# A change to a kernel

A Trainium2 kernel in Tile. Each change is traced through the code before it is run; then its result is given, and at the end why.

## The inputs

From the reference program:

~~~python
kernel_name = 'mk_decoder_postln_d2_seqx_r4_229e72'
~~~

The reference program's inputs, by name, type and shape:

~~~text
x: float32 [4, 512, 256]
ctx_1024: float32 [4, 1601, 256]
fside_1xSxS2_0: float32 [1, 512, 1601]
mask_BxS2_if1: int32 [4, 1601]
L0_attn_theta_K: float32 [256, 256]
L0_attn_theta_V: float32 [256, 256]
L0_attn_theta_Q: float32 [256, 256]
L0_attn_W0: float32 [256, 256]
L0_attn_b0: float32 [256]
L0_xattn_W1: float32 [256, 256]
L0_xattn_b1: float32 [256]
L0_xattn_W2: float32 [256, 256]
L0_xattn_b2: float32 [256]
L0_ffn_Wr: float32 [256, 8]
L0_ffn_br: float32 [8]
L0_ffn_Wi: float32 [8, 256, 1024]
L0_ffn_bi: float32 [8, 1024]
L0_ffn_Wg: float32 [8, 256, 1024]
L0_ffn_bg: float32 [8, 1024]
L0_ffn_Wo: float32 [8, 1024, 256]
L0_ffn_bo: float32 [8, 256]
L0_ffn_gamma: float32 [8, 256]
L0_ffn_beta: float32 [8, 256]
L1_attn_w_qkv: float32 [768, 256]
L1_attn_w_out: float32 [256, 256]
L1_xattn_Wq: float32 [256, 256]
L1_xattn_bq: float32 [256]
L1_xattn_Wk: float32 [256, 256]
L1_xattn_bk: float32 [256]
L1_xattn_Wv: float32 [256, 256]
L1_xattn_bv: float32 [256]
L1_xattn_Wo: float32 [256, 256]
L1_xattn_bo: float32 [256]
L1_ffn_ln_gamma: float32 [256]
L1_ffn_ln_beta: float32 [256]
L1_ffn_fc1_q: int32 [256, 1024]
L1_ffn_fc1_scales: float32 [2, 1024]
L1_ffn_fc1_bias: float32 [1024]
L1_ffn_fc2_q: int32 [1024, 256]
L1_ffn_fc2_scales: float32 [8, 256]
L1_ffn_fc2_bias: float32 [256]
~~~

## The kernel

This version passes the check below. Parts that the changes do not touch are left out, as marked.

~~~python
import math
from contextlib import ExitStack, contextmanager
import concourse.bass as bass
import concourse.tile as tile
from concourse import mybir
from concourse.masks import make_identity
from concourse._compat import with_exitstack
F32 = mybir.dt.float32
I32 = mybir.dt.int32
BF16 = mybir.dt.bfloat16
AF = mybir.ActivationFunctionType
ALU = mybir.AluOpType
AX = mybir.AxisListType
PSUM = bass.MemoryType.PSUM
P = 128
B, S, D = 4, 512, 256
S2 = 1601
NT = S // P
NKT = (S2 + P - 1) // P
KLAST = S2 - (NKT - 1) * P
E, FF = 8, 1024
NF = FF // P
NH, HD = 16, 16
# ... lines 24 to 29 left out
def kn_of(kt):
    return P if kt < NKT - 1 else KLAST
@with_exitstack
def decoder(ctx: ExitStack, tc: tile.TileContext, a: dict, out: bass.AP):
# ... lines 34 to 38 left out
    def psum_stage(n, pairs=3):
        with tc.tile_pool(name=f"psA{n}", bufs=pairs, space=PSUM) as pa:
            with tc.tile_pool(name=f"psB{n}", bufs=8 - 2 * pairs, space=PSUM) as pb:
# ... lines 42 to 45 left out
    def bank():
        return psum["B"].tile([P, 512], F32, tag="bank", name="bank")
# ... lines 48 to 59 left out
    def weight(pool, name):
        src = a[name]
        t = pool.tile([P, 2, src.shape[1]], F32, tag=name, name=name)
        nc.sync.dma_start(t, src.rearrange("(c p) n -> p c n", p=P))
        return t
# ... lines 65 to 88 left out
    def normalize(dst, r):
        mv = moments(r)
        rs = rstd_of(mv, eps5)
        for t in range(NT):
            nc.vector.tensor_scalar(
                dst[:, t, :], r[:, t, :], mv[:, t, 0:1], rs[:, t : t + 1], ALU.subtract, ALU.mult
# ... lines 95 to 145 left out
        ps = wide()
# ... lines 147 to 153 left out
    def to_xT(b):
        nc.scalar.copy(xT[b], transposed(x[b]))
    def mm(ps, terms):
        n = len(terms)
        for i, (l, r) in enumerate(terms):
            nc.tensor.matmul(ps, l, r, start=(i == 0), stop=(i == n - 1))
    ph2in = ExitStack()
    p2in = ph2in.enter_context(tc.tile_pool(name="p2in", bufs=1))
    with (
        psum_stage(2, 2),
        tc.tile_pool(name="p1w", bufs=1) as p1w,
        tc.tile_pool(name="p1", bufs=2) as p1,
        ExitStack() as ordered,
    ):
        thK = weight(p1w, "thKT")
        thQ = weight(p1w, "thQT")
        thV = weight(p1w, "thVT")
        thKr = weight(p1w, "thK")
        w0T = weight(p1w, "w0T")
# ... lines 173 to 176 left out
        ps = wide()
        for c in range(2):
            mm(ps[:, c, :D], [(thKr[:, e, c * P : (c + 1) * P], w0T[:, e, :]) for e in range(2)])
        nc.vector.tensor_tensor(merged, ps[:, :, :D], thV, ALU.subtract)
        b0b = p1w.tile([P, D], F32, tag="b0b", name="b0b")
        ps = bank()
        mm(ps[:, :D], [(ones, b0)])
        nc.vector.tensor_copy(b0b, ps[:, :D])
        w1 = weight(p2in, "w1")
        w2T = weight(p2in, "w2T")
        b1 = column(p2in, "b1")
        b2 = column(p2in, "b2")
        fs = p2in.tile([P, NT, S2], F32, tag="fs", name="fs")
        nc.sync.dma_start(fs, a["fside"].rearrange("o (t p) k -> p (o t) k", p=P))
        def load_ctxT(pool, b):
            t = pool.tile([P, 2, S2], F32, tag="ctxT", name="ctxT")
            nc.sync.dma_start(t, a["ctxT"][b].rearrange("(c p) k -> p c k", p=P))
            return t
        KHALF = (NKT + 1) // 2
        def load_ctx(b):
            ta = p2in.tile([P, KHALF, D], F32, tag="ctxa", name="ctxa")
            nc.sync.dma_start(ta, a["ctx"][b, : KHALF * P].rearrange("(t p) d -> p t d", p=P))
            tb = p2in.tile([P, NKT - KHALF, D], F32, tag="ctxb", name="ctxb")
            n = (NKT - 1) * P
            nc.sync.dma_start(
                tb[:, : NKT - 1 - KHALF, :],
                a["ctx"][b, KHALF * P : n].rearrange("(t p) d -> p t d", p=P),
            )
            nc.sync.dma_start(tb[:KLAST, NKT - 1 - KHALF, :], a["ctx"][b, n:])
            return [ta[:, k, :] for k in range(KHALF)] + [tb[:, k, :] for k in range(NKT - KHALF)]
        ctx_first = (load_ctxT(p2in, 0), load_ctx(0))
        ROWS = E * B * S
        xs = tc.dram_tile((ROWS, D), F32, name="xs")
# ... lines 210 to 217 left out
        def ttt(b):
# ... lines 219 to 221 left out
            for n, w in (("kT", thK), ("qT", thQ)):
                ps = wide()
                for o in range(2):
                    mm(ps[:, o, :], [(w[:, c, o * P : (o + 1) * P], xT[b][:, c, :]) for c in range(2)])
                t = p1.tile([P, 2, S], F32, tag=n, name=n)
                nc.scalar.copy(t, ps)
                kq.append(t)
# ... lines 229 to 233 left out
            for i in range(NT):
# ... lines 235 to 237 left out
                for w, t in enumerate((kT, qT)):
                    mm(ps[:, w, n], [(kT[:, c, blk], t[:, c, n]) for c in range(2)])
# ... lines 240 to 247 left out
            for l in range(1, NLEV):
                pt = bank()
# ... lines 250 to 252 left out
                nc.scalar.copy(back, pt.rearrange("p (j q) -> p j q", q=P))
                pa = bank()
                for j in range(NT):
                    mm(pa[:, j * P : (j + 1) * P], [(dg[:, j, :], inv[:, j, :])])
# ... lines 257 to 261 left out
                pc = bank()
                for j in range(NT):
                    mm(pc[:, j * P : (j + 1) * P], [(back[:, j, :], mid[:, j, :])])
# ... lines 265 to 269 left out
            def out_of(j):
                ps = bank()
                mm(
# ... lines 273 to 277 left out
            for j in range(NT):
                blk = slice(j * P, (j + 1) * P)
                ps = bank()
                mm(
# ... lines 282 to 289 left out
                ps = bank()
                mm(ps[:, :D], [(inv[:, j, :], rs[:, j, :])])
                nc.scalar.copy(z[:, j, :], ps[:, :D])
# ... lines 293 to 299 left out
        while going:
# ... lines 301 to 304 left out
            if waiting and len(going) < 2 and turn >= 7:
                going.append(ttt(waiting.pop(0)))
# ... lines 307 to 313 left out
    BLK = 2 * P
    NDYN = 2 * B * S // BLK - 1
    ys = tc.dram_tile(((E + NDYN) * BLK, D), F32, name="ys")
    def load_expert(e, names, pool):
        ts = []
        for name in names:
# ... lines 320 to 322 left out
            else:
                nc.gpsimd.indirect_dma_start(
                    t, None, a[name], bass.IndirectOffsetOnAxis(ap=e, axis=0)
                )
            ts.append(t)
# ... lines 328 to 331 left out
    wr = weight(prt, "Wr")
# ... lines 333 to 335 left out
    before = prt.tile([P, P], F32, tag="before", name="before")
# ... lines 337 to 373 left out
    def route(b):
        ps = bank()
        pl = ps[:, : NT * E].rearrange("p (t e) -> p t e", e=E)
        for t in range(NT):
            blk = slice(t * P, (t + 1) * P)
            mm(pl[:, t, :], [(xT[b][:, c, blk], wr[:, c, :]) for c in range(2)] + [(ones, br)])
# ... lines 380 to 413 left out
        ps = bank()
        pr = ps[:, : NT * E]
        mm(
# ... lines 417 to 426 left out
        for other, dst in ((pr.rearrange("p (t e) -> p t e", e=E), ranks), (i8, eks)):
# ... lines 428 to 430 left out
            nc.vector.tensor_reduce(
                dst[:, mine], own.rearrange("p k t e -> p (k t) e"), AX.X, ALU.add
            )
        rows = rsm.tile([P, 2 * NT], I32, tag="rows", name="rows")
        placed.append(rows)
        nc.vector.scalar_tensor_tensor(
            out=rows, in0=eks[:, mine], scalar=float(B * S), in1=ranks[:, mine], op0=ALU.mult, op1=ALU.add
        )
        picks.append(ws)
    placed = []
    def scatter(b, done=lambda inst: None):
        rows = placed[b]
        for t in range(NT):
            for k in range(2):
                done(
                    nc.gpsimd.indirect_dma_start(
                        xs, bass.IndirectOffsetOnAxis(ap=rows[:, k * NT + t : k * NT + t + 1], axis=0), x[b][:, t, :], None
                    )
                )
    def blocks_left():
        ps = bank()
        mm(ps[:, :E], [(full, carry)])
        n = prt.tile([P, E], F32, tag="n", name="n")
        nc.vector.tensor_copy(n, ps[:, :E])
        more = prt.tile([P, E, E - 1], F32, tag="more", name="more")
        nc.vector.tensor_tensor(
            more,
            n[:, :, None].to_broadcast([P, E, E - 1]),
            fields["more"][:, None, :].to_broadcast([P, E, E - 1]),
            ALU.is_gt,
        )
        nb = prt.tile([P, E], F32, tag="nb", name="nb")
        nc.vector.tensor_reduce(nb, more, AX.X, ALU.add)
        upto = prt.tile([P, E, E], F32, tag="upto", name="upto")
        nc.vector.tensor_tensor(
            upto,
            nb[:, None, :].to_broadcast([P, E, E]),
            fields["upto"].rearrange("p (e f) -> p e f", f=E),
            ALU.mult,
        )
        cum = prt.tile([P, E], F32, tag="cum", name="cum")
        nc.vector.tensor_reduce(cum, upto, AX.X, ALU.add)
        past = prt.tile([P, NDYN, E], F32, tag="past", name="past")
        nc.vector.tensor_tensor(
            past,
            cum[:, None, :].to_broadcast([P, NDYN, E]),
            fields["dyn"][:, :, None].to_broadcast([P, NDYN, E]),
            ALU.is_le,
        )
        ei = prt.tile([P, NDYN], F32, tag="ei", name="ei")
        nc.vector.tensor_reduce(ei, past, AX.X, ALU.add)
        nc.vector.tensor_tensor(past, past, nb[:, None, :].to_broadcast([P, NDYN, E]), ALU.mult)
        j = prt.tile([P, NDYN], F32, tag="j", name="j")
        nc.vector.tensor_reduce(j, past, AX.X, ALU.add)
        nc.vector.tensor_tensor(j, fields["dyn"], j, ALU.subtract)
        nc.vector.tensor_scalar(j, j, 1.0, float(E - 1), ALU.add, ALU.min)
        nc.vector.tensor_scalar(ei, ei, float(E - 1), None, ALU.min)
        wf = prt.tile([P, NDYN], F32, tag="wf", name="wf")
        nc.vector.tensor_scalar(wf, ei, float(P), fields["p"][:, 0:1], ALU.mult, ALU.add)
        xf = prt.tile([P, NDYN], F32, tag="xf", name="xf")
        nc.vector.tensor_scalar(xf, j, float(BLK), None, ALU.mult)
        nc.vector.scalar_tensor_tensor(
            out=xf, in0=ei, scalar=float(B * S), in1=xf, op0=ALU.mult, op1=ALU.add
        )
        wrow = prt.tile([P, NDYN], I32, tag="wrow", name="wrow")
        nc.vector.tensor_copy(wrow, wf)
        xrow = prt.tile([P, 2, NDYN], I32, tag="xrow", name="xrow")
        for h in range(2):
            nc.vector.tensor_scalar(xrow[:, h, :], xf, fields["p"][:, h : h + 1], None, ALU.add)
        nc.vector.tensor_tensor(cum, cum, nb, ALU.subtract)
        sc = prt.tile([P, NCH, E], F32, tag="sc", name="sc")
        nc.vector.tensor_tensor(sc, sels, cum[:, None, :].to_broadcast([P, NCH, E]), ALU.mult)
        yf = prt.tile([P, NCH], F32, tag="yf", name="yf")
        nc.vector.tensor_reduce(yf, sc, AX.X, ALU.add)
        nc.vector.tensor_tensor(yf, yf, eks, ALU.subtract)
        nc.vector.tensor_scalar(yf, yf, float(E - 1), float(BLK), ALU.add, ALU.mult)
        far = prt.tile([P, NCH], F32, tag="far", name="far")
        nc.vector.tensor_scalar(far, ranks, float(BLK), None, ALU.is_ge)
        nc.vector.tensor_tensor(yf, yf, far, ALU.mult)
        nc.vector.tensor_tensor(yf, yf, ranks, ALU.add)
        nc.vector.scalar_tensor_tensor(
# ... lines 512 to 517 stand in the diff
        gram = p2.tile([P, 2, D], F32, tag="gram", name="gram", bufs=1)
        side = p2.tile([P, 2], F32, tag="side", name="side", bufs=1)
        ps = wide()
        for o in range(2):
            mm(ps[:, o, :D], [(w2T[:, h, o * P : (o + 1) * P], w1[:, h, :]) for h in range(2)])
        nc.vector.tensor_copy(wT, ps[:, :, :D])
        ps = bank()
        for o in range(2):
            mm(ps[:, o : o + 1], [(w2T[:, h, o * P : (o + 1) * P], b1[:, h : h + 1]) for h in range(2)])
        nc.vector.tensor_tensor(b21, ps[:, :2], b2, ALU.add)
        ps = wide()
        for c in range(2):
            mm(ps[:, c, :D], [(wT[:, o, c * P : (c + 1) * P], wT[:, o, :]) for o in range(2)])
        nc.vector.tensor_copy(gram, ps[:, :, :D])
        ps = bank()
        for c in range(2):
            mm(ps[:, c : c + 1], [(wT[:, o, c * P : (c + 1) * P], b21[:, o : o + 1]) for o in range(2)])
        nc.vector.tensor_copy(side, ps[:, :2])
        QSCALE = 1.0 / math.sqrt(D)
        parts = ((0, 1024), (1024, S2 - 1024))
        steps = [(b, t) for b in range(B) for t in range(NT)]
        ctxTs, ctxns = {0: ctx_first[0]}, {0: ctx_first[1]}
        qs, scs, sums, pTs, rs_ = {}, {}, {}, {}, {}
        def more_columns(b):
            if b < B:
                ctxTs[b] = load_ctxT(p2 if b % 2 else p2in, b)
        def queries(b):
            q = p2.tile([P, 2, S], F32, tag="q", name="q", bufs=1)
            ps = wide()
            for o in range(2):
                mm(ps[:, o, :], [(gram[:, c, o * P : (o + 1) * P], xT[b][:, c, :]) for c in range(2)])
            for o in range(2):
                nc.vector.tensor_scalar(
                    q[:, o, :], ps[:, o, :], side[:, o : o + 1], QSCALE, ALU.add, ALU.mult
                )
            qs[b] = q
        def scored(b, t):
            blk = slice(t * P, (t + 1) * P)
            sc = p2.tile([P, S2], F32, tag="sc", name="sc")
            mx = small.tile([P, 2], F32, tag="mx", name="mx")
            for h, (k0, kw) in enumerate(parts):
                ps = wide()
                flat = ps.rearrange("p a n -> p (a n)")
                for s0 in range(0, kw, 512):
                    s1 = min(s0 + 512, kw)
                    mm(
                        flat[:, s0:s1],
                        [(qs[b][:, c, blk], ctxTs[b][:, c, k0 + s0 : k0 + s1]) for c in range(2)],
                    )
                nc.vector.tensor_tensor_reduce(
                    out=sc[:, k0 : k0 + kw],
                    in0=flat[:, :kw],
                    in1=fs[:, t, k0 : k0 + kw],
                    scale=1.0,
                    scalar=LOWEST,
                    op0=ALU.add,
                    op1=ALU.max,
                    accum_out=mx[:, h : h + 1],
                )
            nm = small.tile([P, 1], F32, tag="nm", name="nm")
            nc.vector.tensor_reduce(nm, mx, AX.X, ALU.max, negate=True)
            sm = small.tile([P, 1], F32, tag="sm", name="sm")
            nc.scalar.activation(sc, sc, AF.Exp, bias=nm, accum_out=sm)
            scs[b, t], sums[b, t] = sc, sm
        def turned(b, t):
            sc = scs.pop((b, t))
            pT = p2.tile([P, NKT, P], F32, tag="pT", name="pT")
            for k0 in (0, 8):
                ps = wide()
                flat = ps.rearrange("p a n -> p (a n)")
                for kt in range(k0, min(k0 + 8, NKT)):
                    kn = kn_of(kt)
                    nc.tensor.transpose(
                        flat[:kn, (kt - k0) * P : (kt - k0 + 1) * P], sc[:, kt * P : kt * P + kn], ident
                    )
                if k0 == 0:
                    nc.scalar.copy(pT[:, 0:8, :], flat.rearrange("p (k q) -> p k q", q=P))
                else:
                    n = NKT - 1 - k0
                    nc.vector.tensor_copy(
                        pT[:, k0 : NKT - 1, :], flat[:, : n * P].rearrange("p (k q) -> p k q", q=P)
                    )
                    nc.vector.tensor_copy(pT[:KLAST, NKT - 1, :], flat[:KLAST, n * P : (n + 1) * P])
            pTs[b, t] = pT
        def weighted(b, t):
            pT = pTs.pop((b, t))
            if t == 0:
                rs_[b] = p2.tile([P, NT, D], F32, tag="r", name="r", bufs=1)
            ps = bank()
            mm(ps[:, :D], [(pT[: kn_of(kt), kt, :], ctxns[b][kt][: kn_of(kt)]) for kt in range(NKT)])
            rs = small.tile([P, 1], F32, tag="rs", name="rs")
            nc.vector.reciprocal(rs, sums.pop((b, t)))
            nc.vector.scalar_tensor_tensor(
                out=rs_[b][:, t, :], in0=ps[:, :D], scalar=rs, in1=x[b][:, t, :], op0=ALU.mult, op1=ALU.add
            )
        def closing(b):
            r = rs_.pop(b)
            mv = moments(r)
            rs = rstd_ln(mv)
            yield
            for t in range(NT):
                nc.vector.tensor_scalar(
                    x[b][:, t, :], r[:, t, :], mv[:, t, 0:1], rs[:, t : t + 1], ALU.subtract, ALU.mult
                )
            for _ in range(2):
                yield
            to_xT(b)
            for _ in range(2):
                yield
            yield from route(b)
            if b < B - 1:
                scatter(b)
        ordered.enter_context(tc.manual_schedule())
        tc.keep_in_program_order(nc.scalar.preload_act_table_set(EXP_AND_LN))
        more_columns(1)
# ... lines 633 to 638 stand in the diff
        for i in range(len(steps) + 1):
            if i + 1 < len(steps):
                b, t = steps[i + 1]
                scored(b, t)
                if t == NT - 1:
                    more_columns(b + 2)
                    if b + 1 < B:
                        queries(b + 1)
            tail()
            if i < len(steps):
                turned(*steps[i])
            tail()
            if i > 0:
                b, t = steps[i - 1]
                weighted(b, t)
                if t == NT - 1:
                    if b + 1 < B:
# ... lines 656 to 663 stand in the diff
    ph2in.close()
# ... lines 665 to 671 stand in the diff
    liveb = p4a.tile([P, B, 2], F32, tag="liveb", name="liveb")
    bob = p4a.tile([P, D], F32, tag="bob", name="bob")
    def const(pool, name, shape, queue):
        t = pool.tile(shape, F32, tag=name, name=name)
        queue.dma_start(t, a[name])
        return t
    qd = [tc.dram_tile((NH * 32, S), F32, name=f"qd{b}") for b in range(B)]
    ksd = [tc.dram_tile((NH * 32, S), F32, name=f"ksd{b}") for b in range(B)]
    kcd = [tc.dram_tile((NH * 32, S2), F32, name=f"kcd{b}") for b in range(B)]
    def by_head(t):
        return t.rearrange("(h r) n -> h r n", r=32)
    def behind(t, rows):
        nc.scalar.dma_start(by_head(t)[:, HD:, :], a[rows].rearrange("(h r) n -> h r n", r=HD))
    def group_tiles(pool, name, n):
        return [
            pool.tile([P, n + 1], F32, tag=f"{name}{g}", name=f"{name}{g}")[:, :n] for g in range(NG)
        ]
    def values_tile(pool, name, n):
        t = pool.tile([P, n, NH * VW + HD - 1], F32, tag=name, name=name)
        nc.gpsimd.memset(t[:, :, NH * VW :], 0.0)
        heads = t[:, :, : NH * VW].rearrange("p k (h r) -> p k h r", r=VW)
        nc.gpsimd.memset(heads[:, :, :, HD : HD + 1], 1.0)
        return t
    with tc.tile_pool(name="p3", bufs=2) as p3, ExitStack() as ordered:
        W = {}
        for name in ("qkvQ", "qkvK", "xaQ", "xaK", "qkvV", "xaV", "outP", "xaO"):
            W[name] = weight(plw, name)
        bqc = column(plw, "bq")
        bkc = column(plw, "bk")
        bvc = column(plw, "bv")
        bo_x = row(plw, "xa_bo")
        def begin(i):
            e = i if i < E else wrow[:, i - E : i - E + 1]
            xb = p3.tile([P, 2, D], F32, tag="xb", name="xb", bufs=3)
            if i < E:
                nc.sync.dma_start(
                    xb, xs[i * B * S : i * B * S + BLK, :].rearrange("(h p) d -> p h d", p=P)
                )
            else:
                for h in range(2):
                    nc.gpsimd.indirect_dma_start(
                        xb[:, h, :],
                        None,
                        xs,
                        bass.IndirectOffsetOnAxis(ap=xrow[:, h, i - E : i - E + 1], axis=0),
                    )
            wi, wg = expert_first[i] if i < 2 else load_expert(e, expert_in, pmw)
            return i, e, wi, wg, xb
        def turned(i, e, wi, wg, xb):
            ps = bank()
            pv = ps.rearrange("p (c n) -> p c n", c=2)
            for c in range(2):
                for h in range(2):
                    nc.tensor.transpose(
                        pv[:, c, h * P : (h + 1) * P], xb[:, h, c * P : (c + 1) * P], ident
                    )
            xbT = p3.tile([P, 2, BLK], F32, tag="xbT", name="xbT")
            nc.vector.tensor_copy(xbT, pv)
            return i, e, wi, wg, xb, xbT
        def first_half(i, e, wi, wg, xb, xbT):
            (wo,) = load_expert(e, ("eWo",), p3)
            g = p3.tile([P, NF, BLK], F32, tag="g", name="g")
            for w, func in ((wi, AF.Gelu), (wg, AF.Sigmoid)):
                for f0 in range(0, NF, 4):
                    ps = wide()
                    pv = ps.rearrange("p a (h n) -> p (a h) n", n=BLK)
                    dst = g[:, f0 : f0 + 4, :]
                    if w is wg:
                        dst = p3.tile([P, 4, BLK], F32, tag="sg", name="sg")
                    for k in range(4):
                        f = f0 + k
                        mm(
                            pv[:, k, :],
                            [
                                (w[:, c * FF + f * P : c * FF + (f + 1) * P], xbT[:, c, :])
                                for c in range(2)
                            ],
                        )
                    for k in range(4):
                        bias = w[:, 2 * FF + f0 + k : 2 * FF + f0 + k + 1]
                        nc.scalar.activation(dst[:, k, :], pv[:, k, :], func, bias=bias)
                    if w is wg:
                        part = g[:, f0 : f0 + 4, :]
                        nc.vector.tensor_tensor(part, part, dst, ALU.mult)
# ... lines 756 to 758 left out
        def second_half(i, wo, xb, g):
            ps = bank()
            pv = ps.rearrange("p (h d) -> p h d", d=D)
            for h in range(2):
                blk = slice(h * P, (h + 1) * P)
                mm(pv[:, h, :], [(g[:, f, blk], wo[:, f * D : (f + 1) * D]) for f in range(NF)])
# ... lines 765 to 778 left out
        def attention_first():
            ready["diagq"] = const(p4a, "c_diagq", [P, 896], nc.scalar)
            later = p3.tile([P, 2 * P], F32, tag="c_later", name="c_later", bufs=1)
            nc.scalar.dma_start(later, a["c_later"])
            ready["later"] = p4a.tile([P, 2 * P], BF16, tag="later", name="later")
            yield
            nc.gpsimd.tensor_copy(ready["later"], later)
# ... lines 786 to 788 left out
            for i, k0 in enumerate(range(0, S2, 512)):
                kw = min(512, S2 - k0)
                for h in range(2):
                    nc.scalar.dma_start(at[2 * i + h][:, :kw], a["ctxT"][0, h * P : (h + 1) * P, k0 : k0 + kw])
            yield
            for i, k0 in enumerate(range(0, S2, 512)):
                kw = min(512, S2 - k0)
# ... lines 796 to 799 left out
                for t, name in zip(pair, ("c_cos", "c_sin")):
                    nc.scalar.dma_start(t, a[name][:, k0 : k0 + kw])
# ... lines 802 to 811 left out
            for i in range(2 * NT):
                t = p4a.tile([P, 4, 32], F32, tag=f"ng{i}", name=f"ng{i}")
                nc.gpsimd.memset(t, 0.0)
                ngs.append(t)
# ... lines 816 to 818 left out
            ready["vals"] = [values_tile(p4a, "v0", NKT)]
            yield
            any_ = p3.tile([4 * B, 4], F32, tag="any", name="any", bufs=1)
            for c, k0 in enumerate(range(0, S2, 401)):
                kw = min(401, S2 - k0)
                mi = p3.tile([4 * B, 401], I32, tag="mi", name="mi", bufs=1)[:, :kw]
                for b in range(B):
                    nc.sync.dma_start(
                        mi[4 * b : 4 * b + 4, :], a["mask"][b, k0 : k0 + kw].partition_broadcast(4)
# ... lines 828 to 830 left out
                nc.sync.dma_start(mrow[:, k0 : k0 + kw], mf)
                nc.vector.tensor_reduce(any_[:, c : c + 1], mf, AX.X, ALU.max)
                yield
            for b in range(B):
                nc.scalar.dma_start(
                    by_head(kcd[b])[:, HD + 4, :], mrow[4 * b].partition_broadcast(NH)
# ... lines 837 to 846 left out
            ps = bank()
            mm(ps[:, : 4 * B], [(ones16, dia)])
# ... lines 849 to 852 left out
            ps = bank()
            mm(ps[0:1, :D], [(bvc[:, c : c + 1], W["xaO"][:, c, :]) for c in range(2)])
            nc.vector.tensor_tensor(bo_x, bo_x, ps[0:1, :D], ALU.add)
            yield
            ps = bank()
            mm(ps[:, :D], [(ones, bo_x)])
# ... lines 859 to 862 left out
        read = [begin(0), begin(1)]
# ... lines 864 to 866 left out
        for i in range(1, n):
            if i + 1 < n:
                read.append(begin(i + 1))
# ... lines 870 to 881 left out
    with ExitStack() as s4:
# ... lines 883 to 889 left out
        chunks = [(k, min(512, S2 - k)) for k in range(0, S2, 512)]
        NBIG = S2 // 512
        TAIL = S2 - NBIG * 512
# ... lines 893 to 897 left out
        diagq, later_, qt, kself, ngs, vself, vals = (
            ready[k] for k in ("diagq", "later", "qt", "ks", "ngs", "vself", "vals")
        )
        kcross = group_tiles(p4c, "kc", S2)
        def to_rows(dram, c, k0, kw, src):
            nc.sync.dma_start(by_head(dram)[8 * c : 8 * c + 8, :HD, k0 : k0 + kw], src)
# ... lines 904 to 906 left out
        index = {u: i for i, u in enumerate(units)}
# ... lines 908 to 913 left out
        def combined(b):
            ws = picks[b]
            def gather(y, t, k):
                i = (2 * b + k) * NT + t
                nc.gpsimd.indirect_dma_start(
                    y, None, ys, bass.IndirectOffsetOnAxis(ap=yrows[:, i : i + 1], axis=0)
# ... lines 920 to 940 left out
            def turned(c):
# ... lines 942 to 946 left out
                nc.scalar.copy(xT[b][:, c, :], ps)
# ... lines 948 to 953 left out
        def self_rows(b, c):
            def item(name, dram, scale):
                ps = one()
                mm(ps, [(W[name][:, i, c * P : (c + 1) * P], xT[b][:, i, :]) for i in range(2)])
# ... lines 958 to 965 left out
        def self_values(b):
            def item(k):
                ps = one()[:, :D]
                mm(ps, [(xT[b][:, c, k * P : (k + 1) * P], W["qkvV"][:, c, :]) for c in range(2)])
                dst = vself[b % 2][:, k, : NH * VW].rearrange("p (h r) -> p h r", r=VW)
                nc.scalar.copy(dst[:, :, :HD], ps.rearrange("p (h r) -> p h r", r=HD))
# ... lines 972 to 987 left out
        def chunk(n):
            while len(chunk_tiles) < min(n + 2, len(stream)):
                b, c = stream[len(chunk_tiles)]
                k0, kw = chunks[c]
                t = p4.tile([P, 2, 512], F32, tag="cx", name="cx", bufs=2)
                nc.sync.dma_start(
                    t[:, :, :kw], a["ctxT"][b].rearrange("(c p) k -> p c k", p=P)[:, :, k0 : k0 + kw]
                )
                chunk_tiles.append(t)
            return [chunk_tiles[n][:, h, :] for h in range(2)]
        def context(b, keys, values, here=None):
            def key(src, i, c, eng):
                flush(1)
                k0, kw = chunks[i]
                ps = one()
                mm(ps[:, :kw], [(W["xaK"][:, h, c * P : (c + 1) * P], src()[h][:, :kw]) for h in range(2)])
                raw = raw_tile()
                nc.scalar.activation(raw[:, :kw], ps[:, :kw], AF.Identity, bias=bkc[:, c : c + 1])
                rotated(raw, kw, slice(k0, k0 + kw), eng, ready["turn", i] if here else None)
                going.append(lambda: to_rows(kcd[b], c, k0, kw, raw[:, :kw]))
            def value(src, k):
                kn, c0 = kn_of(k), (k % 4) * P
                ps = one()[:, :D]
                mm(ps[:kn], [(src()[c][:, c0 : c0 + kn], W["xaV"][:, c, :]) for c in range(2)])
                dst = vals[b % 2][:kn, k, : NH * VW].rearrange("p (h r) -> p h r", r=VW)
                nc.scalar.copy(dst[:, :, :HD], ps[:kn].rearrange("p (h r) -> p h r", r=HD))
            items = []
            for i in sorted({*keys, *values}):
                if here is None:
                    src = lambda n=len(stream): chunk(n)
                    stream.append((b, i))
                else:
                    src = lambda i=i: here[2 * i : 2 * i + 2]
                eng = nc.gpsimd if here is None else nc.vector
                if i in keys:
                    items += [lambda s=src, i=i, c=c: key(s, i, c, eng) for c in range(2)]
                if i in values:
                    items += [lambda s=src, k=k: value(s, k) for k in range(4 * i, min(4 * i + 4, NKT))]
            return items
        def cross_queries(b, c):
            def item():
                ps = one()
                mm(ps, [(W["xaQ"][:, h, c * P : (c + 1) * P], xT[b][:, h, :]) for h in range(2)])
# ... lines 1031 to 1035 left out
                going.append(lambda: to_rows(qd[b], c, 0, S, raw))
# ... lines 1037 to 1043 left out
        def slot1(u, s):
            b, g, cross = u
            heads = (2, 3) if s % 2 == 0 else (0, 1)
# ... lines 1047 to 1051 left out
            tiles = [
                (j, slice(j * 32, j * 32 + 32), ps1.tile([P, 512], F32, tag="one", name="one"))
                for j in heads
            ]
            if cross and i == 0:
                for t in range(NT):
                    for j, rows, ps in tiles:
                        mm(
# ... lines 1060 to 1072 left out
            for j, rows, ps in tiles:
                mm(ps, [(qt[g][rows, t * P : (t + 1) * P], kt[rows, c * 512 : (c + 1) * 512])])
            def reduce():
# ... lines 1076 to 1089 left out
                if s % 2 == 1 and c == (NBIG - 1 if cross else 0):
                    nc.vector.tensor_reduce(
                        ngs[(index[u] % 2) * NT + t][:, :, HD],
# ... lines 1093 to 1098 left out
        def subtracted(u):
            pt = one()
            for t in range(NT):
                ng = ngs[(index[u] % 2) * NT + t]
# ... lines 1103 to 1108 left out
        def scores(u, k, half, h):
            b, g, cross = u
            kn = kn_of(k) if cross else P
# ... lines 1112 to 1114 left out
            nc.tensor.matmul(
                ps[:kn], kt[rows, k * P : k * P + kn], q2[rows, :], start=True, stop=cross
            )
            return ps
        def exponents(u, k, half, pair):
            kn = kn_of(k) if u[2] else P
# ... lines 1121 to 1126 left out
            for h, ps in enumerate(pair):
                nc.scalar.activation(ex[:kn, h, :], ps[:kn], AF.Exp)
            state["ex", u, k, half] = ex
        def weighted(u, k, q0=0, q1=S):
            b, g, cross = u
            kn = kn_of(k) if cross else P
            n = NKT if cross else NT
            if k == 0 and q0 == 0:
                state["po"] = psv.tile([P, 512], F32, tag="po", name="po")
            for j in range(4):
                ex = state["ex", u, k, j // 2]
                c0 = (4 * g + j) * VW
                nc.tensor.matmul(
                    state["po"][j * 32 : j * 32 + 32, q0:q1],
                    (vals if cross else vself)[b % 2][:kn, k, c0 : c0 + 32],
                    ex[:kn, j % 2, q0:q1],
# ... lines 1143 to 1147 left out
        def finish(u):
            b, g, cross = u
            ot = p4.tile([P, S], F32, tag="ot", name="ot", bufs=1)
            nc.scalar.copy(ot, state["po"])
# ... lines 1152 to 1154 left out
            def divided():
# ... lines 1156 to 1160 left out
                nc.vector.reciprocal(rd, pv[:, :, :, HD])
                nc.vector.tensor_tensor(
                    at[:, :, g * 64 : (g + 1) * 64].rearrange("p t (j r) -> p t j r", r=HD),
                    pv[:, :, :, :HD],
                    rd[:, :, :, None].to_broadcast([P, NT, 4, HD]),
                    ALU.mult,
                )
            into = extras[index[u] + 1]
# ... lines 1169 to 1171 left out
            def turned(c):
# ... lines 1173 to 1179 left out
                nc.scalar.copy(state["atT"][:, c, :], pt)
            def projected(t):
                ps = one()[:, :D]
                wo = W["xaO" if cross else "outP"]
                mm(ps, [(state["atT"][:, c, t * P : (t + 1) * P], wo[:, c, :]) for c in range(2)])
# ... lines 1185 to 1190 left out
                if t == NT - 1:
                    quiet[index[u] + 1] += ends
            def forward(c):
# ... lines 1194 to 1198 left out
                nc.scalar.copy(xT[b][:, c, :], ps)
# ... lines 1200 to 1207 left out
            if not cross:
                extras[index[u] + 2].insert(0, lambda: forward(0))
                extras[index[u] + 2].insert(1, lambda: forward(1))
        gl, bl, b1f = (column(p4c, n) for n in ("ln_gamma", "ln_beta", "fc1_bias"))
        f1, f2 = [None] * 4, [None] * 4
        def dequantized(i):
            first, m = i < 4, i % 4
            def load():
                q = p4.tile([P, S + 1], I32, tag="raw", name="raw", bufs=4)[:, :S]
                sc = p4.tile([P, S + 1], F32, tag="swp", name="swp")[:, :S]
                if first:
# ... lines 1219 to 1230 left out
            def multiply():
                if first:
                    f1[m] = p4a.tile([P, S + 1], F32, tag=f"ks{m}", name=f"f1{m}")[:, :S]
                    dst = f1[m]
                else:
                    if m % 2 == 0:
                        t = p4a.tile([P, NT, NH * VW + HD - 1], F32, tag=f"vs{m // 2}", name=f"f2{m}")
                        t = t.rearrange("p k r -> p (k r)")
                        f2[m], f2[m + 1] = t[:, :512], t[:, 512:1024]
                    dst = f2[m]
                q, sc = state.pop(("fc", i))
                nc.vector.scalar_tensor_tensor(
                    out=dst, in0=q, scalar=-128.0, in1=sc, op0=ALU.add, op1=ALU.mult
# ... lines 1244 to 1271 left out
        def block(b):
            hidden = []
            def chunk_of(f):
                if not hidden:
                    if b % 2 == 0:
                        for g in range(3):
                            t = p4c.tile([P, S2 + 1], F32, tag=f"kc{g}", name=f"h{g}")
# ... lines 1279 to 1284 left out
            def first(f):
# ... lines 1286 to 1288 left out
                mm(ps, [(w[c][:, cols], xT[b][:, c, :]) for c in range(2)])
                nc.scalar.activation(chunk_of(f), ps, AF.Silu, bias=b1f[:, f : f + 1])
            def second(t):
                ps = spare()[:, :D]
                mm(
                    ps,
                    [
                        (chunk_of(f)[:, t * P : (t + 1) * P], f2[f // 2][:, (f % 2) * D : (f % 2 + 1) * D])
                        for f in range(NF)
                    ],
                )
                nc.vector.scalar_tensor_tensor(
                    out=x[b][:, t, :], in0=ps, scalar=0.5, in1=x[b][:, t, :], op0=ALU.mult, op1=ALU.add
                )
                if t % 2 == 0:
                    return
                xp = x[b][:, t - 1 : t + 1, :]
                mv = moments(xp, 2)
                rs = rstd_newton(mv, 2)
                for h in range(2):
                    nc.vector.tensor_scalar(
                        xp[:, h, :], xp[:, h, :], mv[:, h, 0:1], rs[:, h : h + 1], ALU.subtract, ALU.mult
                    )
                nc.sync.dma_start(
                    out[b].rearrange("(t p) d -> p t d", p=P)[:, t - 1 : t + 1, :], xp
                )
            return [lambda f=f: first(f) for f in range(NF)], [lambda t=t: second(t) for t in range(NT)]
        order1 = [(u, s) for u in units for s in range(slots1(u))]
        ends1, n = {}, 0
        for u in units:
            n += slots1(u)
            ends1[u] = n
        done = {"n": 0}
        def next1():
            n = done["n"]
            for u in units:
                if n == ends1[u] + 2:
                    if ("q2", u) not in state:
                        subtracted(u)
            if n >= len(order1):
                done["n"] += 1
                return lambda: None
            done["n"] += 1
            return slot1(*order1[n])
        for b in range(1, B):
            i = index[b - 1, 0, False]
            summed, normal, turn = combined(b)
            if b == 1:
                first_sums = summed
            else:
                quiet[i - 2] += summed
            quiet[i] += normal
            for c in range(2):
                items, rows = self_rows(b, c)
                extras[i + 1 + 2 * c] += (turn if c == 0 else []) + items
                starts[i + 2 + 2 * c].append(rows)
            extras[i + 2] += self_values(b)
        for b in range(B):
            i = index[b - 1, 0, True] if b else index[B - 1, 0, False]
            for c in range(2):
                items, rows = cross_queries(b, c)
                extras[i + (1 if b else 0) + 2 * c] += items
                starts[i + 2 + 2 * c].append(rows)
            for g in range(NG):
                starts[i + 1 + g].append(lambda b=b, g=g: from_rows(kcross, kcd[b], g))
        tc.keep_in_program_order(nc.scalar.preload_act_table_set(EXP_AND_LN))
        fetch, add, turn = combined(0)
        values1 = context(1, (), range(4))
        keys1 = context(1, range(4), ())
        chunk(0)
        vals.append(values_tile(p4c, "v1", NKT))
        for f in fetch:
            f()
        for f in first_sums:
            f()
        cosT = const(p4c, "c_cos", [P, S2], nc.sync)
        sinT = const(p4c, "c_sin", [P, S2], nc.sync)
        for f in context(0, (), range(4), here=qt + kself):
            f()
        keys0 = context(0, range(4), (), here=qt + kself)
        (k0_, q0_), rows0 = self_rows(0, 0)
        (k1_, q1_), rows1 = self_rows(0, 1)
        for f in keys0[0:2] + keys0[4:6] + values1[:6] + add + values1[6:] + turn:
            f()
        for f in (k0_, q0_, rows0, *keys0[2:4], *keys0[6:8], *self_values(0), k1_, q1_, rows1):
            f()
# ... lines 1375 to 1385 stand in the diff
                extras[index[b, g, True]] += work[:n]
                work = work[n:]
        nothing = lambda: None
        quiet[index[1, 0, True]].append(bias_out)
        for b in range(B - 1):
            i = index[b, NG - 1, True] + 2
            steps, turn = block_input(b)
            quiet[i] += steps[:-1]
            extras[i + 1] += turn
            quiet[i + 2].append(steps[-1])
        loads, products = zip(*(dequantized(i) for i in range(8)))
        work = [loads[0], loads[1], nothing, nothing]
        for i in range(8):
            work += [products[i], loads[i + 2] if i < 6 else nothing, nothing]
        quiet[index[3, 2, True]] += work
        for i, u in enumerate(units):
            for f in starts[i]:
                f()
            nk = NKT if u[2] else NT
            work = extras[i]
            ran = 0
            alone.append(u)
            while done["n"] < ends1[u] + LEAD:
                reduces = [next1() for _ in range(min(2, ends1[u] + LEAD - done["n"]))]
                for f in reduces:
                    f()
                if ran < len(work) - nk // 2:
                    work[ran]()
                    ran += 1
            alone.clear()
            del work[:ran]
            ran = 0
            for k in range(nk):
                behind = (u, k - 1)
                if k == 0:
                    behind = (units[i - 1], (NKT if units[i - 1][2] else NT) - 1) if i else None
                filled = ran < len(work) and ran * nk < (k + 1) * len(work)
                if u == units[-1]:
                    pairs = [[scores(u, k, half, h) for h in range(2)] for half in range(2)]
                    for half in range(2):
                        next1()
                        exponents(u, k, half, pairs[half])
                        if quiet[i]:
                            quiet[i].pop(0)()
                    weighted(*behind)
                for half in range(2 if u != units[-1] else 0):
                    first = scores(u, k, half, 0)
                    reduce = next1()
                    exponents(u, k, half, (first, scores(u, k, half, 1)))
                    reduce()
                    if quiet[i]:
                        quiet[i].pop(0)()
                    if behind is None:
                        pass
                    elif not filled:
                        weighted(*behind, half * 256, half * 256 + 256)
                    elif half == 0:
                        weighted(*behind)
                while filled and ran < len(work) and ran * nk < (k + 1) * len(work):
                    work[ran]()
                    ran += 1
            while ran < len(work):
                work[ran]()
                ran += 1
            while quiet[i]:
                quiet[i].pop(0)()
        weighted(units[-1], NKT - 1)
        def ending():
            for work in (extras[len(units)], quiet[len(units)]):
                while work:
                    work.pop(0)()
                    yield
            steps, turn = block_input(B - 1, rstd_newton)
            for f in steps[:-1] + turn + steps[-1:]:
                f()
                yield
        firsts, seconds = zip(*(block(b) for b in range(B)))
        rest = ending()
        for work in (firsts[0], firsts[1], seconds[0], firsts[2], seconds[1], firsts[3], seconds[2], seconds[3]):
            if work is firsts[3]:
                for _ in rest:
                    pass
            for f in work:
                f()
                next(rest, None)
# ... lines 1471 to 1485 left out
def _constants():
# ... lines 1487 to 1494 left out
    lev.append(s <= t)
# ... lines 1496 to 1512 left out
    kc = np.zeros((4, 16, S2), f)
# ... lines 1514 to 1521 left out
    inv = (f(1.0) / np.power(f(10000.0), np.arange(0, HD, 2, dtype=f) / f(HD))).astype(f)
    fr = (np.arange(S2, dtype=f)[:, None] * inv[None, :]).astype(f)
    em = np.concatenate([fr, fr], 1).T
    sgn = np.where(np.arange(HD) % 2 == 0, -1.0, 1.0)[:, None].astype(f)
# ... lines 1526 to 1528 left out
def _arrange(v):
    qkv = v["L1_attn_w_qkv"]
    o = {
# ... lines 1532 to 1557 left out
        "xaV": v["L1_xattn_Wv"].T,
# ... lines 1559 to 1590 left out
~~~

## The check

Each version is built for the chip and then run in the instruction-level simulator with its race detector on. The run must end, and the outputs must be finite and agree with the reference within bounds. A version can fail by a data race, a semaphore race, a deadlock, NaN or inf, wrong values, a read of memory that it has not written, or a refusal by the build. The simulator fills memory that was never written with NaN and refuses most reads of bytes that still belong to an earlier tile. Tile gives a tile its slot at its first write; tiles of one tag take their slots in the order in which the code first writes them, while other ready work may be reordered; a deadlock over slots is found when the kernel is built.

## Change 1, to the kernel above

~~~diff
--- before.py
+++ after.py
@@ -512,6 +512,9 @@
             out=yrows, in0=eks, scalar=float(BLK), in1=yf, op0=ALU.mult, op1=ALU.add
         )
         return wrow, xrow
+    VW = HD + 1
+    VROW = NH * VW + HD - 1
+    vd = {b: tc.dram_tile((P, NKT * VROW), F32, name=f"vd{b}") for b in (2, 3)}
     with tc.tile_pool(name="p2", bufs=2) as p2, ExitStack() as ordered:
         wT = p2.tile([P, 2, D], F32, tag="wT", name="wT", bufs=1)
         b21 = p2.tile([P, 2], F32, tag="b21", name="b21", bufs=1)
@@ -633,6 +636,38 @@
         queries(0)
         scored(*steps[0])
         tails = []
+        xaV = weight(p2, "xaV")
+        values, places = [], {}
+        def value(b, k):
+            if not places:
+                big = p2in.tile([P, NT * S2], F32, tag="fs", name="v23")
+                rest = p2in.tile([P, KHALF * D], F32, tag="ctxa", name="v2")
+                for i in range(NKT):
+                    places[3, i] = big[:, i * VROW : (i + 1) * VROW]
+                    j = NKT + i
+                    places[2, i] = (
+                        big[:, j * VROW : (j + 1) * VROW] if i < 9 else rest[:, (i - 9) * VROW : (i - 8) * VROW]
+                    )
+                for b_ in (2, 3):
+                    nc.gpsimd.memset(places[b_, NKT - 1], 0.0)
+                for t in (big[:, : 22 * VROW], rest[:, : 4 * VROW]):
+                    t = t.rearrange("p (k r) -> p k r", r=VROW)
+                    nc.gpsimd.memset(t[:, :, NH * VW :], 0.0)
+                    heads = t[:, :, : NH * VW].rearrange("p k (h r) -> p k h r", r=VW)
+                    nc.gpsimd.memset(heads[:, :, :, HD : HD + 1], 1.0)
+            kn = kn_of(k)
+            ps = bank()[:, :D]
+            mm(ps[:kn], [(ctxTs[b][:, c, k * P : k * P + kn], xaV[:, c, :]) for c in range(2)])
+            dst = places[b, k][:kn, : NH * VW].rearrange("p (h r) -> p h r", r=VW)
+            nc.scalar.copy(dst[:, :, :HD], ps[:kn].rearrange("p (h r) -> p h r", r=HD))
+            if b == 2 and k == NKT - 1:
+                nc.sync.dma_start(vd[2][:, : 9 * VROW], big_of(2, 0, 9))
+                nc.sync.dma_start(vd[2][:, 9 * VROW :], big_of(2, 9, NKT))
+            if b == 3 and k == NKT - 1:
+                nc.sync.dma_start(vd[3], big_of(3, 0, NKT))
+        def big_of(b, k0, k1):
+            first = places[b, k0]
+            return bass.AP(first.tensor, first.offset, [first.ap[0], [1, (k1 - k0) * VROW]])
         def tail():
             if tails and next(tails[0], tails) is tails:
                 tails.pop(0)
@@ -656,8 +691,14 @@
                         ctxns[b + 1] = load_ctx(b + 1)
                     tails.append(closing(b))
             tail()
+        values = [lambda b=b, k=k: value(b, k) for b in (2, 3) for k in range(NKT)]
         while tails:
             tail()
+            for f in values[:2]:
+                f()
+            values = values[2:]
+        for f in values:
+            f()
         ordered.close()
         scatter(B - 1, lambda inst: unordered("xs", inst))
         wrow, xrow = blocks_left()
@@ -665,7 +706,6 @@
     late_w, late_a = ExitStack(), ExitStack()
     plw = late_a.enter_context(tc.tile_pool(name="plw", bufs=1))
     QS = 1.0 / math.sqrt(HD)
-    VW = HD + 1
     p4a = late_a.enter_context(tc.tile_pool(name="p4a", bufs=1))
     mrow = tc.dram_tile((4 * B, S2), F32, name="mrow")
     live = p4a.tile([P, 4 * B], F32, tag="live", name="live")
@@ -1375,11 +1415,11 @@
         flush(0)
         for i, (n0, n1) in enumerate(((0, 4), (4, 6), (6, 7), (7, 8))):
             extras[i] = keys1[n0:n1] + extras[i]
-        later = [
-            context(2, range(4), ()) + context(3, range(2), ()),
-            context(3, range(2, 4), ()) + context(2, (), range(4)),
-            context(3, (), range(4)),
-        ]
+        later = [context(2, range(4), ()), context(3, range(4), ())]
+        for b in (2, 3):
+            starts[index[b - 1, 1, True]].append(
+                lambda b=b: nc.sync.dma_start(vals[b % 2].rearrange("p k r -> p (k r)"), vd[b])
+            )
         for b, work in enumerate(later):
             for g in range(NG):
                 n = -(-len(work) // (NG - g))
~~~

### Trace

**Step 1. The hunks.**
- Hunk 1 defines `VW`, `VROW` and DRAM tiles `vd[2]`, `vd[3]`, each `[P, NKT * VROW]`.
- Hunk 2 adds `xaV` to pool `p2`, and `value`/`big_of`. These open new tiles under tags `fs` and `ctxa` of `p2in`, take `bank()` PSUM, write SBUF through gpsimd and scalar, and store to `vd` on the sync queue.
- Hunk 3 runs 26 values, two per tail and then the remainder.
- Hunk 4 removes the later `VW`.
- Hunk 5 drops batch 2 and 3 values from `later`, moves batch 3 keys together, and loads `vals[b % 2]` from `vd[b]` in `starts[index[b - 1, 1, True]]`.

**Step 2. Sizes.** `NKT` = 13, `KLAST` = 65, `VW` = 17, and `VROW` = 272 + 15 = 287. `big` has 4 × 1601 = 6404 columns. `places[3, 0..12]` covers 0 to 3731. `places[2, 0]` has j = 13 and starts at 3731; `places[2, 8]` has j = 21 and ends at 22 × 287 = 6314, inside 6404. `places[2, 9..12]` takes 4 × 287 = 1148 of the 7 × 256 = 1792 columns of `rest`. The tiles match the byte sizes of `fs` and `ctxa`. `vd[2]` splits into 9 and 4 rows, `vd[3]` is 13 rows: both sides of each DMA agree.

**Step 3. Do the reused slots still hold live data?** `fs` is last read by `scored(3, 3)`, traced in the main loop at i = 14. `ctxa` is last read by `weighted(3, 3)`, at i = 16. The first `value` call comes after that loop. The first write of `big` is `nc.gpsimd.memset(places[b_, NKT - 1], 0.0)` with `b_` = 2 landing in `rest` and `b_` = 3 in `big`. Every wait points at an earlier instruction, so manual program order gives no cycle here.

**Step 4. Are `ctxTs[2]` and `ctxTs[3]` intact?** `load_ctxT(p2 if b % 2 else p2in, b)` puts batch 2 in the single `p2in` slot after batch 0, and batch 3 in `p2` beside batch 1. The calls for b = 4 and 5 stop at `if b < B`. No later `ctxT` tile exists, and `ph2in.close()` stands after the values. Both are readable.

**Step 5. Is any byte stored to `vd` unwritten?** For k < 12 the copy writes 16 × 16 data columns on 128 partitions. For k = 12 only 65 partitions are copied, but the memset zeroed all 287 columns on all partitions beforehand. Columns 272 to 286 and column 16 of each head are set over 22 rows of `big` and 4 of `rest`. Batch 2 runs first; at its k = 12 both `rest` and rows 13 to 21 of `big` are complete. Batch 3 stores after its own k = 12. Everything is written. The order of zero memset and then ones memset on the same bytes is kept by Tile, which tracks the overlap.

**Step 6. Operand legality.** The copy reads PSUM and writes SBUF on ScalarE; the memsets touch SBUF only; the DMAs go SBUF to DRAM. The Trainium skill's PSUM page bars GpSimd and DMA from PSUM, and none of these has a PSUM operand there. Matmul output is `ps[:kn]` × 256 columns, half a bank. `big_of` keeps the partition pair `first.ap[0]` and one run of up to 3731 elements. The SBUF page warns about running past a tensor's row: 3731 + 9 × 287 = 6314 < 6404 and 1148 < 1792, so the hand-built pattern stays inside.

**Step 7. Does the hand-built pattern keep its dependency?** It reuses `first.tensor` and `first.offset`, so the pattern names the same tile. Tracking by tensor covers the store against the copies and against the pool's release. Nothing printed contradicts that, though the builder's treatment of `bass.AP` is not shown.

**Step 8. PSUM in the tails.** `psum_stage(0)` leaves 8 − 6 = 2 banks. Each value takes one and frees it at its copy. `route(3)` may hold a bank over a yield; lines 380 to 413 are left out. Two values per tail could come to the held slot only if slots rotated strictly; Tile takes from a free pool, so one held bank leaves one. That is a residual doubt, without a printed failure.

**Step 9. Space.** `xaV` in `p2` is 2 × 256 × 4 = 2048 bytes times two buffers, 4 KiB. The whole total cannot be formed, since `prt`, `expert_first` and other tiles are left out.

**Step 10. Is the value arithmetic the same?** The old `value` multiplied `src()[c][:, c0 : c0 + kn]` by `W["xaV"][:, c, :]` with no bias. The new one uses `ctxTs[b][:, c, k * P : k * P + kn]` and the same weight `a["xaV"]`. The head layout is identical to `values_tile`, whose row is also 287. The flattened `vals` tile is 13 × 287, as is `vd`.

**Step 11. When do the loads hit `vals`?** `cross_queries(0)` is attached at `index[B - 1, 0, False]`, which suggests all self units come first; lines 904 to 906 are left out. On that reading cross units run 16 to 31. Batch 2 loads at unit 21; batch 0's last `weighted` is issued in unit 20 as `behind`. Batch 3 loads at unit 25; batch 1's last is in unit 24. First uses are at units 24 and 28. The old code wrote values at neighbouring places. Tile orders the sync DMA after those readers and the `vd` store before the load.

**Step 12. Do the keys still land before `from_rows`?** Keys of batch 2: eight items, two per unit in 16 to 19. `flush(1)` precedes each append of a key, so up to two key `to_rows` stay pending. If still pending then, both are pushed out by the two batch 3 keys of unit 20 before `starts[21]` reads `kcd[2]`.

Keys of batch 3 end in unit 23 with two pending; `from_rows(kcross, kcd[3], 0)` is in `starts[25]`. `starts[24]` holds `rows` of `cross_queries(2, 1)`. Its body is left out, but the `item` of `cross_queries` only appends its `to_rows` to `going`, so `rows` there likely flushes all of `going`, the two pending key writes included. This closes on inference rather than on a printed line.

**Step 13. Stream order.** Contexts are created as values 1, keys 1, keys 2, keys 3, and consumed in that order, so `chunk(n)` with two `cx` buffers never returns to an older tile. `keys` over `range(4)` matches four chunks.

**Step 14. Weighing.** No certain fault was found. Residual doubts, in order: 4 KiB more SBUF, a flush in unseen `rows`, and the hand-built pattern. The riskiest new access is the load of `vals[b % 2]`, closed by `starts[index[b - 1, 1, True]]` lying after batch b − 2's last `weighted`. The forecast is a pass.

Verdict before the run: it passes the check (chance of passing: 77 in 100).

### Result

The version passed the check. It also gave the right result on a Trainium2 chip.

## Why change 1 passed

A near version read memory that it had not written, or went out of bounds:

~~~text
RuntimeError: Attempt to read data for sbuf tensor v2_2661 (id: 332) accessed memory that's potentially conflicting with
  - ctxa_2353 (line 197, id: 288)
~~~

From that version to this one:

~~~diff
--- before.py
+++ after.py
@@ -649,4 +649,6 @@
                         big[:, j * VROW : (j + 1) * VROW] if i < 9 else rest[:, (i - 9) * VROW : (i - 8) * VROW]
                     )
+                for b_ in (2, 3):
+                    nc.gpsimd.memset(places[b_, NKT - 1], 0.0)
                 for t in (big[:, : 22 * VROW], rest[:, : 4 * VROW]):
                     t = t.rearrange("p (k r) -> p k r", r=VROW)
~~~

The easiest place to break is the store of block 12. `kn_of(12)` is 65, so `nc.scalar.copy` fills only 65 partitions of `places[b, 12]`, while `big_of` hands the DMA all 128. The later memsets cover only columns 272 to 286 and column 16 of each 17-column head. On partitions 65 to 127 that leaves 16 × 16 = 256 of 287 columns with no writer except `nc.gpsimd.memset(places[b_, NKT - 1], 0.0)`.

The near version lacks exactly that loop. Its message names a read of `v2` bytes that conflict with `ctxa`, the earlier tile of the same `p2in` slot. `places[2, 12]` is columns 861 to 1147 of `v2`, so the reader is `nc.sync.dma_start(vd[2][:, 9 * VROW :], big_of(2, 9, NKT))`, the only read of `v2` in the printed code; the message itself does not print the instruction. Block 12 of batch 3, in `v23` over old `fs` bytes, has the same gap, but its store comes later.

The deciding rule is the check's stated one, shown by the message: most reads of bytes that still belong to an earlier tile are refused, this store's among them. In the printed `weighted`, values are read as `[:kn, k, ...]`, so those 63 partitions would not reach the output there; no run of the near version on a chip is shown.

The trace in hindsight. Step 5 decided the case: it named the 65 copied partitions and the memset that "zeroed all 287 columns on all partitions beforehand". Step 14 ranked the load of `vals[b % 2]` as the riskiest access, whereas the near version broke at the store in step 5.

The pass settles step 9's space doubt and, for this check, steps 7, 8 and 12. On step 7, the message reports the read under the name `v2`. Step 11 rested on the left-out unit order, step 12 on the unseen bodies of `flush` and `rows`, and step 7 on unprinted treatment of `bass.AP`. The trace named no certain fault.

To carry over. When a change stores a whole reused-slot tile whose last block is computed on fewer partitions, list the writer of every remaining partition and column before the store, even if later code never uses them.
